# A change to a kernel

A Trainium2 kernel in raw Bass. Each change is traced through the code before it is run; then its result is given, and at the end why.

## The inputs

From the reference program:

~~~python
kernel_name = 'mk_hybrid_d1_jaxref_r8_7be352'
~~~

The reference program's inputs, by name, type and shape:

~~~text
L0_attn_a_x: float32 [2, 512, 256]
L0_attn_a_qkv: float32 [256, 768]
L0_attn_a_o_proj: float32 [256, 256]
L0_attn_a_gamma: float32 [256]
L0_attn_a_beta: float32 [256]
L0_attn_b_D_param: float32 [256]
L0_attn_b_log_dt: float32 [256]
L0_attn_b_A_real_log: float32 [256, 8]
L0_attn_b_A_imag: float32 [256, 8]
L0_attn_b_C_re: float32 [256, 8]
L0_attn_b_C_im: float32 [256, 8]
L0_ffn_gate_w: float32 [256, 768]
L0_ffn_up_w: float32 [256, 768]
L0_ffn_down_w: float32 [768, 256]
L0_ffn_gate_scale: float32 [768]
L0_ffn_up_scale: float32 [768]
L0_ffn_down_scale: float32 [256]
~~~

## The kernel

This version passes the check below. Parts that the changes do not touch are left out, as marked.

~~~python
from contextlib import ExitStack
import numpy as np
import concourse.bass as bass
from concourse import mybir
F32 = mybir.dt.float32
F16 = mybir.dt.float16
BF16 = mybir.dt.bfloat16
U32 = mybir.dt.uint32
I32 = mybir.dt.int32
ALU = mybir.AluOpType
ACT = mybir.ActivationFunctionType
AX_X = mybir.AxisListType.X
P = 128
# ... lines 14 to 24 left out
def hybrid_layer(nc, x, qkv, o_proj, gamma, beta, d_param, log_dt, a_real_log, a_imag, c_re, c_im,
                 gate_w, up_w, down_w, gate_scale, up_scale, down_scale, out):
    B, S, H = x.shape
    KEY = qkv.shape[1] // 3
    I = gate_w.shape[1]
    N = a_imag.shape[1]
    T = S // P
    C = H // P
    M = I // P
    K = B * T
    HN = C * N
    assert KEY == H and C == 2 and T == 4 and B == 2 and H * 2 == 512
    ctx = ExitStack()
    with ctx:
        def sb(name, shape, dt=F32):
            return ctx.enter_context(nc.sbuf_tensor(name, shape, dt))
        def sem(name):
            return ctx.enter_context(nc.semaphore(name))
        x_in = sb("x_in", [P, K, H])
        x_plus = sb("x_plus", [P, K, H])
        x1 = sb("x1", [P, K, H])
        x2 = sb("x2", [P, K, H])
        x3 = x_plus
        x4 = x_in
        normed = sb("normed", [P, K, H])
        h_rows = sb("h_rows", [P, T, H])
        scaled_down = sb("scaled_down", [P, K, H])
        qkv_sb = sb("qkv_sb", [P, C, 3 * KEY])
        wo_sb = sb("wo_sb", [P, C, H])
        w_turned = sb("w_turned", [P, 3, C, H])
        wqk = sb("wqk", [P, C, H])
        wvo = sb("wvo", [P, C, H])
        xn_cols = sb("xn_cols", [P, B, C, S])
        g_cols = sb("g_cols", [P, B, C, S])
        v_rows = sb("v_rows", [P, B, T, H])
        probs = sb("probs", [P, 2, S])
        probs_cols = sb("probs_cols", [P, 2, S])
        neg_max = sb("neg_max", [P, K])
        row_sum = sb("row_sum", [P, K])
        inv_sum = sb("inv_sum", [P, K])
        gate_raw = sb("gate_raw", [P, C, I])
        up_raw = sb("up_raw", [P, C, I])
        down_raw = sb("down_raw", [P, M, H])
# ... lines 68 to 72 left out
        down16 = sb("down16", [P, M, H], BF16)
        largest = sb("largest", [P, 4])
        beyond = sb("beyond", [P, 4])
        down_scale_all = sb("down_scale_all", [P, H])
        ident = sb("ident", [P, P])
# ... lines 78 to 81 left out
        neg_half = sb("neg_half", [P, K])
# ... lines 83 to 89 left out
        stats = sb("stats", [P, 4, K, 6])
        mean_var = sb("mean_var", [P, 4, K, 2])
        var_eps = sb("var_eps", [P, 5, K])
        rstd = sb("rstd", [P, 5, K])
        one_rstd = sb("one_rstd", [P, K])
        std = sb("std", [P, K])
        mean_rstd = sb("mean_rstd", [P, 4, K])
        neg_mean_rstd = sb("neg_mean_rstd", [P, 4, K])
        neg_x_plus = sb("neg_x_plus", [P, K])
# ... lines 99 to 104 left out
        FUSED = 4
        fused = sb("fused", [P, FUSED, S])
        f_head = sb("f_head", [P, M, S], F16)
        f_tail = sb("f_tail", [P, M, S], F16)
        s4d_in = sb("s4d_in", [P, 4, HN])
        e_in = sb("e_in", [P, HN + C])
        s4d = sb("s4d", [P, 40, HN + C])
        two_k = sb("two_k", [P, HN + C], I32)
        taps = sb("taps", [P, 2, C])
        taps_all = sb("taps_all", [P, 2, H])
# ... lines 115 to 121 stand in the diff
        a_loaded, c_loaded = sem("a_loaded"), sem("c_loaded")
# ... lines 123 to 129 stand in the diff
        scales_turned, scales_ready = sem("scales_turned"), sem("scales_ready")
        dve_step = sem("dve_step")
        stats_ready = [sem(f"stats_ready{n}") for n in range(4)]
        rstd_ready = [sem(f"rstd_ready{n}") for n in range(4)]
        shift_ready = [sem(f"shift_ready{n}") for n in range(4)]
        std_ready, z2_ready, conv_ready = sem("std_ready"), sem("z2_ready"), sem("conv_ready")
        z_ready, z_by_act, z_turned = sem("z_ready"), sem("z_by_act"), sem("z_turned")
        xn_by_act, xn_by_dve = sem("xn_by_act"), sem("xn_by_dve")
        w_turned_pe, w_turned_ready = sem("w_turned_pe"), sem("w_turned_ready")
        wqk_made, wvo_made, wqk_ready, wvo_ready = sem("wqk_made"), sem("wvo_made"), sem("wqk_ready"), sem("wvo_ready")
# ... lines 140 to 144 left out
        attn_made, x1_ready = sem("attn_made"), sem("x1_ready")
# ... lines 146 to 149 left out
        grid_ready, gate_up_ready, down_ready = sem("grid_ready"), sem("gate_up_ready"), sem("down_ready")
        down_rounded = sem("down_rounded")
# ... lines 152 to 158 left out
        tanh_in, tanh_out, trig_in, trig_out, magnitude_ready, taps_ready = sem("tanh_in"), sem("tanh_out"), sem("trig_in"), sem("trig_out"), sem("magnitude_ready"), sem("taps_ready")
# ... lines 160 to 187 left out
        BANK_WT, BANK_WQK, BANK_WVO, BANK_PARAMS, BANK_SCALES, BANK_NORMS = [4, 5, 3], 2, 3, 7, 4, 5
        BANK_Z = [[0, 1], [4, 5]]
        BANK_G = [[6, 7], [0, 1]]
        BANK_V = [[2, 3], [4, 5]]
        BANK_S, BANK_PT, BANK_O = [6, 7], [2, 3], [0, 1]
# ... lines 193 to 197 left out
        BANK_H, BANK_GATE, BANK_UP, BANK_DOWN = [4, 5], [6, 2], [7, 3], [0, 1]
# ... lines 199 to 203 left out
        def _(sp):
            def load_x(n):
                sp.dma_start(x_in[:, 2 * n:2 * n + 2, :], x_tiles[:, 2 * n:2 * n + 2, :]).then_inc(x_loaded[n], 16)
            def load_chunks(to, array, loaded):
                sp.dma_start(to, array.rearrange("(c p) n -> p c n", p=P)).then_inc(loaded, 16)
            def load_rows(to, vectors, loaded):
                at = 0
                for vector in vectors:
                    n = vector.shape[0] // P
                    sp.dma_start(to[at:at + n, :], vector.rearrange("(m p) -> m p", p=P)).then_inc(loaded, 16)
# ... lines 214 to 216 left out
            load_x(1)
            load_chunks(qkv_sb[:, :, KEY:2 * KEY], qkv[:, KEY:2 * KEY], k_loaded)
            load_rows(param_rows, (gamma, beta, log_dt, d_param), params_loaded)
            load_chunks(qkv_sb[:, :, 2 * KEY:], qkv[:, 2 * KEY:], v_loaded)
            load_x(2)
            load_x(3)
            load_chunks(wo_sb[:], o_proj, wo_loaded)
            load_rows(scale_rows, (gate_scale, up_scale), scales_loaded)
            load_chunks(gate_raw[:], gate_w, w_loaded[0])
# ... lines 226 to 237 stand in the diff
                sp.wait_ge(x4_by_pool, k + 2)
                store(slice(k, k + 2))
            sp.wait_ge(x4_by_dve, 2)
            store(slice(T, T + 2))
            for t in (2, 3):
                sp.wait_ge(x4_by_dve, t + 1)
                store(slice(T + t, T + t + 1))
            sp.wait_ge(out_stored, 16 * 5)
        @block.gpsimd
        def _(pool):
# ... lines 248 to 252 left out
            step(pool.memset(ident[:], 0.0))
            pool.affine_select(out=ident[:], in_=ident[:], compare_op=ALU.not_equal, fill=1.0, base=0,
# ... lines 255 to 259 left out
            def inverse_std(n, k, count=1, twice=False, negative_mean=False, with_std=False):
                pool.wait_ge(stats_ready[n], k + count)
                factor, eps = (1.0 + EPS, EPS * EPS) if twice else (1.0, EPS)
                mark(pool.tensor_scalar(var_eps[:, n, k:k + count], mean_var[:, n, k:k + count, 1], factor, eps, ALU.mult, ALU.add))
                if negative_mean:
                    mark(pool.tensor_scalar(mean_rstd[:, n, k:k + count], mean_var[:, n, k:k + count, 0], -1.0, 1.0,
                                            ALU.mult, ALU.mult))
                settle()
                power = pool.tensor_tensor(rstd[:, n, k:k + count], var_eps[:, n, k:k + count], neg_half[:, 0:count], ALU.pow)
                power.then_inc(rstd_ready[n], count)
                if not negative_mean:
                    return
                pool.wait_ge(rstd_ready[n], k + count)
                if with_std:
                    pool.tensor_tensor(std[:, k:k + count], var_eps[:, n, k:k + count], rstd[:, n, k:k + count],
                                       ALU.mult).then_inc(std_ready, count)
                pool.tensor_tensor(neg_mean_rstd[:, n, k:k + count], mean_rstd[:, n, k:k + count],
                                   rstd[:, n, k:k + count], ALU.mult).then_inc(shift_ready[n], count)
# ... lines 278 to 286 left out
            def taps_begin():
                pool.wait_ge(c_loaded, 32)
                pool.wait_ge(magnitude_ready, 1)
                pool.wait_ge(trig_out, 1)
                product(17, at(14), at(16))
                product(19, at(12), at(12))
                settle()
                mark(pool.tensor_scalar(at(18), at(17), 1.0, 1.0, ALU.add, ALU.mult))
                mark(pool.tensor_scalar(at(19), at(19), -2.0, 1.0, ALU.mult, ALU.mult))
                settle()
                product(22, at(18), at(11))
                settle()
                product(20, at(18), at(19))
                product(24, ci, at(22))
                settle()
                product(21, at(20), at(17), ALU.add)
                product(23, cr, at(22))
                settle()
                product(25, cr, at(21))
                product(26, ci, at(21))
                mark(pool.tensor_scalar(at(35), at(21), 1.0, 1.0, ALU.add, ALU.mult))
                settle()
            def taps_middle():
                product(25, at(25), at(24), ALU.subtract)
                product(26, at(23), at(26), ALU.add)
                settle()
                product(30, at(25), decay)
                product(31, at(26), omega)
                product(33, at(25), omega)
                product(34, at(26), decay)
                settle()
                product(32, at(31), at(30), ALU.subtract)
                product(34, at(33), at(34), ALU.add)
                settle()
                product(33, at(32), at(29))
                product(34, at(34), at(29))
                settle()
                product(35, at(35), at(33))
                product(36, at(34), at(22))
                settle()
                product(37, at(35), at(36), ALU.add)
                settle()
            def taps_end():
                parts = [s4d[:, n, 0:HN].rearrange("p (c n) -> p c n", c=C) for n in (33, 37)]
                width = N
                while width > 1:
                    width //= 2
                    for part in parts:
                        mark(pool.tensor_tensor(part[:, :, 0:width], part[:, :, 0:width], part[:, :, width:2 * width], ALU.add))
                    settle()
                mark(pool.tensor_scalar(s4d[:, 38, 0:C], parts[0][:, :, 0], 2.0, 1.0, ALU.mult, ALU.mult))
                settle()
                pool.tensor_tensor(taps[:, 0, :], s4d[:, 38, 0:C], d_params, ALU.add)
                pool.tensor_scalar(taps[:, 1, :], parts[1][:, :, 0], 2.0, 1.0, ALU.mult, ALU.mult).then_inc(taps_ready, 1)
            def constants():
# ... lines 342 to 349 left out
                pool.tensor_copy(ident16[:], ident[:]).then_inc(consts_ready, 1)
# ... lines 351 to 358 left out
            def round_weight(w, rounded, ready):
# ... lines 360 to 363 left out
                for part in pieces:
                    last = pool.tensor_tensor(flat(rounded)[:, part], lifted[w][:, part], grid[w][:, part], ALU.subtract)
                last.then_inc(ready, 1)
# ... lines 367 to 375 left out
            for k in range(0, T, 2):
                inverse_std(0, k, 2, twice=True)
            constants()
            for k in range(T, K, 2):
                inverse_std(0, k, 2, twice=True, negative_mean=True)
            round_weight(0, gate16, gate_up_ready)
            x_plus_scales()
            angle_squares()
            round_weight(1, up16, gate_up_ready)
            def tail(s, m):
                j = part_of(s, m)
                pool.wait_ge(f_head_ready, j + 1)
                pool.tensor_tensor(f_of(f_tail, j), fused_of(j), f_of(f_head, j), ALU.subtract).then_inc(f_tail_by_pool, 1)
            def add_x1(k):
                pool.wait_ge(down_read, k + 1)
                pool.tensor_tensor(x2[:, k, :], scaled_down[:, k, :], x1[:, k, :], ALU.add).then_inc(x2_by_pool, 1)
            def add_x3(k):
                pool.wait_ge(down_read, K + k + 1)
# ... lines 394 to 411 stand in the diff
                pool.tensor_scalar(down16[:, m, :], down_q[:, m, :], bound[:, 6, m:m + 1], 1.0, ALU.mult,
                                   ALU.mult).then_inc(down_ready, 1)
# ... lines 414 to 426 stand in the diff
            tail(2, 4)
            for t in range(T):
                lag_tap(t)
# ... lines 430 to 442 stand in the diff
            inverse_std(3, 6, 2, negative_mean=True)
            tail(4, 2)
            for k in range(T):
                add_x3(k)
            tail(5, 2)
        @block.scalar
        def _(act):
            def turned(w):
                act.wait_ge(w_turned_pe, w + 1)
                act.activation(w_turned[:, w, :, :].rearrange("p c n -> p (c n)"), psum[:, BANK_WT[w], :],
                               ACT.Copy).then_inc(w_turned_ready, 1)
            def xn_chunk(b):
                act.wait_ge(params_ready, 1)
                act.wait_ge(z_turned, C * b + 1)
                act.activation(xn_cols[:, b, 0, :], psum[:, BANK_Z[b][0], :], ACT.Identity, scale=gammas[:, 0:1],
                               bias=betas[:, 0:1]).then_inc(xn_by_act, 1)
            def g_part(b):
                act.wait_ge(g_made, C * b + 1)
                act.activation(g_cols[:, b, 0, :], psum[:, BANK_G[b][0], :], ACT.Copy,
                               scale=float(KEY) ** -0.5).then_inc(g_by_act, 1)
            def v_part(b):
                act.wait_ge(v_made, 2 * b + 1)
                act.activation(v_rows[:, b, 0:2, :].rearrange("p t n -> p (t n)"), psum[:, BANK_V[b][0], :],
                               ACT.Copy).then_inc(v_by_act, 1)
            act.dma_start(e_in[:, 0:HN].rearrange("p (c n) -> p c n", c=C),
                          a_real_log.rearrange("(c p) n -> p c n", p=P)).then_inc(a_loaded, 16)
            with nc.allow_non_contiguous_dma(reason="256 time steps, one per partition"):
# ... lines 470 to 477 left out
            act.activation(wqk[:].rearrange("p c n -> p (c n)"), psum[:, BANK_WQK, :], ACT.Copy).then_inc(wqk_ready, 1)
            xn_chunk(0)
            turned(2)
            for k in range(T, K):
# ... lines 482 to 486 left out
            act.activation(wvo[:].rearrange("p c n -> p (c n)"), psum[:, BANK_WVO, :], ACT.Copy).then_inc(wvo_ready, 1)
# ... lines 488 to 494 left out
            act.activation(scales[:], psum[:, BANK_SCALES, 0:2 * M], ACT.Copy).then_inc(scales_ready, 1)
# ... lines 496 to 506 left out
            def exp_scores(k):
# ... lines 508 to 511 left out
                act.activation(probs[:, k % 2, 0:W], psum[:, BANK_S[k % 2], 0:W], ACT.Exp,
                               bias=neg_max[:, k:k + 1], accum_out=row_sum[:, k:k + 1]).then_inc(probs_ready, 1)
            def copy_probs(k):
                W = P * (k % T + 1)
                act.wait_ge(probs_turned, k + 1)
                if k >= 2:
                    act.wait_ge(attn_made, k - 1)
                act.activation(probs_cols[:, k % 2, 0:W], psum[:, BANK_PT[k % 2], 0:W],
                               ACT.Copy).then_inc(probs_cols_ready, 1)
            def copy_h(s):
                for c in range(C):
                    act.wait_ge(h_turned, C * s + c + 1)
                    act.activation(h_head[:, c, cols(s)], psum[:, BANK_H[c], cols(s)], ACT.Copy).then_inc(h_head_ready, 1)
# ... lines 525 to 529 left out
            copy_probs(0)
            v_part(1)
            for k in range(T):
                add_norm(k)
            for k in range(2, K):
                exp_scores(k)
                copy_probs(k - 1)
                if k < 2 + T:
                    add_norm(k + 2)
                if k == 6:
# ... lines 540 to 547 stand in the diff
                if u >= 2:
                    act.wait_ge(fused_ready, u - 1)
                act.activation(gated[:, u % 2, cols(s)], psum[:, BANK_GATE[m % 2], cols(s)], ACT.Silu,
                               scale=gate_scales[:, m:m + 1]).then_inc(gated_ready, 1)
            def head(s, m):
                j = part_of(s, m)
                act.wait_ge(fused_ready, unit(s, PARTS[j][1][-1]) + 1)
                act.activation(f_of(f_head, j), fused_of(j), ACT.Copy).then_inc(f_head_ready, 1)
            def z_rows(k):
                act.wait_ge(shift_ready[2], k + 1)
                act.activation(normed[:, k, :], x2[:, k, :], ACT.Identity, scale=rstd[:, 2, k:k + 1],
# ... lines 559 to 564 stand in the diff
            normalise(1, 3)
            gate(0, 2)
            head(0, 0)
            gate(0, 3)
            gate(0, 4)
            head(0, 2)
            copy_h(1)
            gate(0, 5)
            gate(1, 0)
            head(0, 4)
            gate(1, 1)
            normalise(1, 4)
            normalise(1, 5)
            gate(1, 2)
            head(1, 0)
            gate(1, 3)
            normalise(1, 6)
# ... lines 582 to 603 stand in the diff
            head(2, 4)
            normalise(3, 2)
            normalise(3, 3)
            head(2, 5)
            copy_h(3)
            gate(3, 0)
            gate(3, 1)
            head(3, 0)
            gate(3, 2)
            head(3, 1)
            z_rows(4)
            z_rows(5)
            gate(3, 3)
            head(3, 2)
            z_rows(6)
            z_rows(7)
            gate(3, 4)
            head(3, 3)
            put_mean_back(0)
            put_mean_back(1)
            gate(3, 5)
            head(3, 4)
            normalise(3, 4)
            normalise(3, 5)
            head(3, 5)
            copy_h(4)
            gate(4, 0)
            gate(4, 1)
            gate(4, 2)
            head(4, 0)
            gate(4, 3)
# ... lines 635 to 638 left out
            gate(4, 4)
            head(4, 2)
            gate(4, 5)
            copy_h(5)
            gate(5, 0)
            head(4, 4)
            for m in range(1, 4):
                gate(5, m)
                if m % 2 == 0:
                    head(5, m - 2)
            gate(5, 4)
            head(5, 2)
            head(5, 4)
            gate(5, 5)
            head(5, 5)
        @block.vector
        def _(dve):
# ... lines 656 to 679 left out
            def xn_chunk(b):
                dve.wait_ge(params_ready, 1)
                dve.wait_ge(z_turned, C * b + 2)
                dve.tensor_scalar(xn_cols[:, b, 1, :], psum[:, BANK_Z[b][1], :], gammas[:, 1:2], betas[:, 1:2],
                                  ALU.mult, ALU.add).then_inc(xn_by_dve, 1)
            def g_chunk(b):
                dve.wait_ge(g_made, C * b + 2)
                dve.tensor_scalar(g_cols[:, b, 1, :], psum[:, BANK_G[b][1], :], float(KEY) ** -0.5, None,
                                  ALU.mult).then_inc(g_by_dve, 1)
            def v_half(b):
                dve.wait_ge(v_made, 2 * b + 2)
                dve.tensor_copy(v_rows[:, b, 2:4, :].rearrange("p t n -> p (t n)"),
                                psum[:, BANK_V[b][1], :]).then_inc(v_by_dve, 1)
# ... lines 693 to 709 left out
            def exp_times_dt():
                dve.wait_ge(omega_loaded, 16)
                for c in range(C):
                    dt = s4d[:, 7, HN + c:HN + c + 1]
                    cs = slice(N * c, N * c + N)
                    dve.tensor_scalar(s4d[:, 8, cs], s4d[:, 7, cs], dt, -1.0, ALU.mult, ALU.mult)
                    mark(dve.tensor_scalar(s4d[:, 13, cs], s4d_in[:, 1, cs], dt, None, ALU.mult))
                settle()
# ... lines 718 to 731 left out
            halves = [slice(M * H // 2 * n, M * H // 2 * (n + 1)) for n in range(2)]
            def lift_down():
                dve.wait_ge(grid_ready, 3)
                for part in halves:
                    mark(dve.tensor_tensor(flat(down_raw)[:, part], flat(down_raw)[:, part], grid[2][:, part], ALU.add))
            def lower_down():
                settle()
                for part in halves:
                    last = dve.tensor_tensor(flat(down_q)[:, part], flat(down_raw)[:, part], grid[2][:, part], ALU.subtract)
                last.then_inc(down_rounded, 1)
            def largest_weight(w):
                rounded = (gate16, up16, down_q)[w]
                mark(dve.tensor_reduce(largest[:, w:w + 1], flat(rounded), AX_X, ALU.max, apply_absolute_value=True))
            def mark_beyond():
                settle()
                step(dve.tensor_reduce(largest[:, 3:4], largest[:, 0:3], AX_X, ALU.max))
                dve.tensor_scalar(beyond[:, 0:1], largest[:, 3:4], FP8_LARGEST, None, ALU.is_gt).then_inc(beyond_ready, 1)
            def void_beyond():
                dve.wait_ge(beyond_summed, 1)
                dve.tensor_scalar(beyond[:, 1:2], psum[:, BANK_H[0], 0:1], 0.0, 3e38, ALU.is_gt,
                                  ALU.mult).then_inc(beyond_read, 1)
                dve.wait_ge(beyond_read, 1)
                step(dve.tensor_scalar(beyond[:, 2:3], beyond[:, 1:2], 3e38, None, ALU.mult))
                step(dve.tensor_tensor(beyond[:, 3:4], beyond[:, 2:3], beyond[:, 2:3], ALU.subtract))
                step(dve.tensor_scalar(down_scale_all[:], down_scale_all[:], beyond[:, 3:4], None, ALU.add))
            def read_norms():
                dve.wait_ge(norms_made, 1)
                mark(dve.tensor_scalar(bound[:, 0, :], psum[:, BANK_NORMS, 0:M], 2.26, 5e-4, ALU.mult, ALU.add))
                dve.tensor_scalar(bound[:, 1, :], psum[:, BANK_NORMS, M:2 * M], 2.26, 5e-4, ALU.mult,
# ... lines 761 to 771 left out
            def fit_powers():
                dve.wait_ge(bound_ready, 1)
                step(dve.tensor_scalar(bound[:, 5, :].bitcast(U32), bound[:, 4, :].bitcast(U32), 0x7F800000, None, ALU.bitwise_and))
                step(dve.tensor_scalar(bound[:, 6, :], bound[:, 5, :], 2.0**-80, 2.0**-14, ALU.max, ALU.mult))
                step(dve.reciprocal(bound[:, 7, :], bound[:, 6, :]))
                dve.tensor_tensor(up_scales_fit[:], up_scales, bound[:, 7, :], ALU.mult).then_inc(fit_ready, 1)
            def h_tails(s):
                for c in range(C):
                    dve.wait_ge(h_head_ready, C * s + c + 1)
                    dve.tensor_tensor(h_tail[:, c, cols(s)], psum[:, BANK_H[c], cols(s)], h_head[:, c, cols(s)],
                                      ALU.subtract).then_inc(h_tail_ready, 1)
            def row_max(k):
                dve.wait_ge(scores_made, k + 1)
                dve.tensor_reduce(neg_max[:, k:k + 1], psum[:, BANK_S[k % 2], 0:P * (k % T + 1)], AX_X, ALU.max,
                                  negate=True).then_inc(max_ready, 1)
            def attention_out(k):
# ... lines 788 to 791 left out
                dve.scalar_tensor_tensor(out=x1[:, k, :], in0=psum[:, BANK_O[k % 2], 0:H], scalar=inv_sum[:, k:k + 1],
                                         in1=x_plus[:, k, :], op0=ALU.mult, op1=ALU.add).then_inc(x1_ready, 1)
                dve.wait_ge(x1_ready, k + 1)
                tile_stats(1, [k], x1)
            first_stats(0)
            normalise((0, 1))
            first_stats(2)
            exp_reduce()
            normalise((2, 3))
# ... lines 801 to 840 stand in the diff
                k, t = j % K, j % T
                dve.wait_ge(down_made, j // 2 + 1)
                dve.tensor_tensor(scaled_down[:, k, :], psum[:, BANK_DOWN[t // 2], H * (t % 2):H * (t % 2) + H],
                                  down_scale_all[:], ALU.mult).then_inc(down_read, 1)
            def add_x1(k):
                dve.wait_ge(down_read, k + 1)
                dve.tensor_tensor(x2[:, k, :], scaled_down[:, k, :], x1[:, k, :], ALU.add).then_inc(x2_by_dve, 1)
            def x2_stats(first):
                dve.wait_ge(x2_by_dve, first // 2 + 1)
# ... lines 850 to 856 stand in the diff
                    dve.wait_ge(z2_ready, k + 1)
                    dve.scalar_tensor_tensor(out=x2_lag[:, t, :] if b else x3[:, k, :], in0=taps_all[:, 0, :],
                                             scalar=std[:, k:k + 1], in1=normed[:, k, :], op0=ALU.add,
                                             op1=ALU.mult).then_inc(conv_ready if b else x3_ready, 1)
            def x3_stats(first):
                if first < T:
                    dve.wait_ge(x3_ready, first + 2)
                else:
                    dve.wait_ge(x3_by_pool, first - T + 2)
                tile_stats(3, [first, first + 1], x3)
            def add_x3(k):
                dve.wait_ge(down_read, K + k + 1)
                dve.scalar_tensor_tensor(out=x4[:, k, :], in0=scaled_down[:, k, :], scalar=mean_var[:, 2, k, 0:1],
                                         in1=x3[:, k, :], op0=ALU.add, op1=ALU.add).then_inc(x4_by_dve, 1)
            def fuse(s, m):
# ... lines 872 to 876 left out
                dve.scalar_tensor_tensor(out=fused_at(s, m), in0=psum[:, BANK_UP[m % 2], cols(s)],
                                         scalar=up_scales_fit[:, m:m + 1], in1=gated[:, u % 2, cols(s)],
                                         op0=ALU.mult, op1=ALU.mult).then_inc(fused_ready, 1)
            def tail(s, m):
                j = part_of(s, m)
                dve.wait_ge(f_head_ready, j + 1)
                dve.tensor_tensor(f_of(f_tail, j), fused_of(j), f_of(f_head, j), ALU.subtract).then_inc(f_tail_by_dve, 1)
            def scale_down(ffn, first, count=2):
                for k in range(first, first + count):
                    ffn_scale(K * ffn + k)
            fuse(0, 0)
            fuse(0, 1)
            fuse(0, 2)
            tail(0, 0)
            fuse(0, 3)
# ... lines 892 to 928 stand in the diff
            scale_down(0, 4, 4)
            add_x1(5)
            fuse(3, 0)
            add_x1(7)
            x2_stats(4)
            fuse(3, 1)
            tail(3, 0)
            x2_stats(6)
# ... lines 937 to 945 stand in the diff
            h_tails(4)
            x3_stats(6)
            fuse(4, 0)
            scale_down(1, 0)
            fuse(4, 1)
            fuse(4, 2)
            scale_down(1, 2)
            tail(4, 0)
            fuse(4, 3)
            fuse(4, 4)
            h_tails(5)
            fuse(4, 5)
            fuse(5, 0)
            tail(4, 4)
# ... lines 960 to 962 left out
            tail(5, 0)
# ... lines 964 to 967 left out
            tail(5, 4)
            fuse(5, 5)
            tail(5, 5)
# ... lines 971 to 974 left out
        def _(pe):
            def column(bank, start, width):
                return psum[:, bank, start:start + width]
            pe.wait_ge(ident_ready, 1)
            def warm_up(times):
                for n in range(times):
                    pe.transpose(column(BANK_NORMS, 0, P), ident[:], ident[:])
            warm_up(WARM_UP)
            def turn_w(w, loaded):
                pe.wait_ge(loaded, 16)
                for kc in range(C):
                    for c in range(C):
                        last = pe.transpose(column(BANK_WT[w], kc * H + c * P, P),
                                            qkv_sb[:, c, w * KEY + kc * P:w * KEY + kc * P + P], ident[:])
                last.then_inc(w_turned_pe, 1)
            def fold(bank, left, right):
                for c in range(C):
                    for kc in range(C):
                        last = pe.matmul(column(bank, c * H, H), w_turned[:, left, kc, c * P:c * P + P], right(kc),
                                         start=(kc == 0), stop=(kc == C - 1))
                return last
            def turn_z(b, tiles=range(T)):
                for t in tiles:
                    pe.wait_ge(z_by_act if b else z_ready, t + 1)
                    for c in range(C):
                        turned = pe.transpose(column(BANK_Z[b][c], t * P, P), normed[:, T * b + t, c * P:c * P + P], ident[:])
                        if t == T - 1:
                            turned.then_inc(z_turned, 1)
            def make_g(b):
                pe.wait_ge(xn_by_act, b + 1)
                pe.wait_ge(xn_by_dve, b + 1)
                for j in range(C):
                    for c in range(C):
                        last = pe.matmul(column(BANK_G[b][j], 0, S), wqk[:, c, j * P:j * P + P], xn_cols[:, b, c, :],
                                         start=(c == 0), stop=(c == C - 1))
                    last.then_inc(g_made, 1)
            def make_v(b):
                for t in range(T):
                    for c in range(C):
                        last = pe.matmul(column(BANK_V[b][t // 2], H * (t % 2), H), xn_cols[:, b, c, t * P:t * P + P],
                                         wvo[:, c, :], start=(c == 0), stop=(c == C - 1))
                    if t % 2:
                        last.then_inc(v_made, 1)
# ... lines 1018 to 1021 left out
            pe.transpose(column(BANK_PARAMS, 0, 4 * C), param_rows[:], ident[0:4 * C, 0:4 * C]).then_inc(params_turned, 1)
# ... lines 1023 to 1033 left out
            def scores(k):
# ... lines 1035 to 1045 left out
                for j in range(C):
                    pe.matmul(column(BANK_S[k % 2], 0, W), g_cols[:, b, j, i * P:i * P + P], xn_cols[:, b, j, 0:W],
                              start=(j == 0), stop=(j == C - 1))
                pe.matmul(column(BANK_S[k % 2], i * P, P), ident16[:], mask[:], start=False, stop=True,
                          skip_group_check=True).then_inc(scores_made, 1)
            def turn_probs(k):
# ... lines 1052 to 1057 left out
                for t in range(k % T + 1):
                    last = pe.transpose(column(BANK_PT[k % 2], t * P, P), probs[:, k % 2, t * P:t * P + P], ident[:])
                last.then_inc(probs_turned, 1)
            def attend(k):
                b, i = tile_of[k]
                pe.wait_ge(probs_cols_ready, k + 1)
                if k == T:
                    pe.wait_ge(v_by_act, 2)
                    pe.wait_ge(v_by_dve, 2)
                if k >= 2:
                    pe.wait_ge(x1_ready, k - 1)
                for t in range(i + 1):
                    last = pe.matmul(column(BANK_O[k % 2], 0, H), probs_cols[:, k % 2, t * P:t * P + P],
                                     v_rows[:, b, t, :], start=(t == 0), stop=(t == i))
                last.then_inc(attn_made, 1)
            def channel_norms():
                pe.wait_ge(squares_ready, 2)
                pe.wait_ge(v_by_dve, 2)
                for w in range(2):
                    for m in range(M):
                        for c in range(C):
                            last = pe.matmul(column(BANK_NORMS, M * w + m, 1), square[w][:, c * I + m * P:c * I + m * P + P],
                                             ones16[:, 0:1], start=(c == 0), stop=(c == C - 1))
                last.then_inc(norms_made, 1)
            def turn_h(s, tiles, last=True):
# ... lines 1083 to 1088 left out
                for c in range(C):
                    for k in tiles:
                        turned = pe.transpose(column(BANK_H[c], k % T * P, P), h_rows[:, k % T, c * P:c * P + P], ident[:])
                    if last:
# ... lines 1093 to 1099 left out
            pe.transpose(column(BANK_SCALES, 0, 2 * M), scale_rows[:], ident[0:2 * M, 0:2 * M]).then_inc(scales_turned, 1)
            make_g(1)
            scores(1)
            turn_probs(0)
            pe.wait_ge(scales_ready, 1)
            make_v(1)
            for k in range(2, K):
                scores(k)
                attend(k - 2)
                turn_probs(k - 1)
                if k == 4:
                    channel_norms()
            pe.wait_ge(norms_read, 1)
# ... lines 1113 to 1119 stand in the diff
                for part, ready in ((h_head, h_head_ready), (h_tail, h_tail_ready)):
                    for c in range(C):
                        if m == 0 and w is gate16:
                            pe.wait_ge(ready, s * C + (c + 1))
                        last = pe.matmul(column(bank, cols(s).start, width), w[:, c, m * P:m * P + P], part[:, c, cols(s)],
                                         start=(part is h_head and c == 0), stop=(part is h_tail and c == C - 1))
                last.then_inc(made, 1)
            def gate_up(s, m):
                u = unit(s, m)
                if u >= 2:
                    pe.wait_ge(gated_ready, u - 1)
                project(s, m, gate16, BANK_GATE[m % 2], gate_made)
                if u >= 2:
                    pe.wait_ge(fused_ready, u - 1)
                project(s, m, up16, BANK_UP[m % 2], up_made)
            down_read_before = {2: 4, 3: 8, 4: 10, 5: 12}
            def down(s, m):
                j = part_of(s, m)
                if PARTS[j][2] == "pool":
                    pe.wait_ge(f_tail_by_pool, tails_by("pool", j))
                else:
# ... lines 1141 to 1148 stand in the diff
                    t = k % T
                    for part in (f_head, f_tail):
                        last = pe.matmul(column(BANK_DOWN[t // 2], H * (t % 2), H), part[:, m, t * P:t * P + P],
                                         down16[:, m, :], start=(m == 0 and t % 2 == 0 and part is f_head),
# ... lines 1153 to 1169 stand in the diff
            gate_up(1, 1)
            down(0, 4)
            down(0, 5)
            for m in range(2, 5):
                gate_up(1, m)
            down(1, 0)
            down(1, 1)
            gate_up(1, 5)
            turn_h(2, (4, 5), last=False)
            turn_h(2, (6, 7))
            down(1, 2)
            down(1, 3)
            gate_up(2, 0)
            down(1, 4)
# ... lines 1184 to 1190 stand in the diff
            turn_h(3, (0, 1), last=False)
            down(2, 3)
            turn_h(3, (2, 3))
            down(2, 4)
            down(2, 5)
            for m in range(M):
                gate_up(3, m)
                if m >= 3:
                    down(3, m - 3)
# ... lines 1200 to 1203 left out
            for m in range(4):
                gate_up(4, m)
            gate_up(4, 4)
# ... lines 1207 to 1209 left out
            gate_up(4, 5)
            gate_up(5, 0)
            down(4, 2)
            down(4, 3)
            gate_up(5, 1)
            down(4, 4)
            down(4, 5)
            for m in range(2, 5):
                gate_up(5, m)
            down(5, 0)
            down(5, 1)
            gate_up(5, 5)
# ... lines 1222 to 1225 left out
def kernel(L0_attn_a_x, L0_attn_a_qkv, L0_attn_a_o_proj, L0_attn_a_gamma, L0_attn_a_beta, L0_attn_b_D_param,
# ... lines 1227 to 1235 left out
    for name, value in zip(_INS, given):
        array = np.ascontiguousarray(value)
        arrays[f"in_{name}"] = array
        aps.append(nc.dram_tensor(f"in_{name}", array.shape, mybir.dt.from_np(array.dtype), kind="ExternalInput").ap())
    out = nc.dram_tensor("out", arrays["in_x"].shape, F32, kind="ExternalOutput").ap()
# ... lines 1241 to 1243 left out
~~~

## The check

Each version is built for the chip and then run in the instruction-level simulator with its race detector on. The run must end, and the outputs must be finite and agree with the reference within bounds. A version can fail by a data race, a semaphore race, a deadlock, NaN or inf, wrong values, a read of memory that it has not written, or a refusal by the build. The simulator fills memory that was never written with NaN and refuses most reads of bytes that still belong to an earlier tile. The race detector takes semaphore waits and drains, with what follows from them, as order. Queue order serves between TensorE's matmuls and transposes, except in the row-tile case below; on another engine it does not order a compute instruction's write after an earlier compute instruction's read, whatever the distance. It also counts as data races, when nothing orders them, two engines on one PSUM bank and 32-partition quadrant, reads included; two matmuls from different row tiles of one tiling mode into one bank and quadrant; and two Pool instructions in which different Q7 cores both read or both write the same 16 partitions, the cores being counted from each operand's start partition. A wait on an engine's compute instruction covers its earlier compute instructions. Most reads of SBUF or PSUM bytes last written under another tensor's name are refused, padding included.

## Change 1, to the kernel above

~~~diff
--- before.py
+++ after.py
@@ -115,7 +115,6 @@
         x_lag = sb("x_lag", [P, T, H])
         x2_lag = sb("x2_lag", [P, T, H])
         psum = ctx.enter_context(nc.psum_tensor("psum", [P, 8, 512], F32))
-        taps_dram = nc.dram_tensor("taps_dram", (2, H), F32)
         x_loaded = [sem(f"x_loaded{n}") for n in range(K // 2)]
         q_loaded, k_loaded, v_loaded, wo_loaded = sem("q_loaded"), sem("k_loaded"), sem("v_loaded"), sem("wo_loaded")
         params_loaded, scales_loaded = sem("params_loaded"), sem("scales_loaded")
@@ -123,7 +122,7 @@
         angle_ready, omega_loaded = sem("angle_ready"), sem("omega_loaded")
         w_loaded = [sem("gate_loaded"), sem("up_loaded"), sem("down_loaded")]
         down_scale_loaded = sem("down_scale_loaded")
-        taps_stored, taps_loaded, out_stored = sem("taps_stored"), sem("taps_loaded"), sem("out_stored")
+        taps_spread, taps_loaded, out_stored = sem("taps_spread"), sem("taps_loaded"), sem("out_stored")
         pool_step = sem("pool_step")
         ident_ready, consts_ready = sem("ident_ready"), sem("consts_ready")
         params_turned, params_ready = sem("params_turned"), sem("params_ready")
@@ -226,12 +225,6 @@
             load_chunks(up_raw[:], up_w, w_loaded[1])
             load_chunks(down_raw[:], down_w, w_loaded[2])
             sp.dma_start(down_scale_all[:], down_scale.partition_broadcast(P)).then_inc(down_scale_loaded, 16)
-            sp.wait_ge(taps_ready, 1)
-            with nc.allow_non_contiguous_dma(reason="256 taps, one per partition"):
-                for k in range(2):
-                    sp.dma_start(taps_dram.ap()[k].rearrange("(c p) -> p c", p=P), taps[:, k, :]).then_inc(taps_stored, 16)
-            sp.wait_ge(taps_stored, 32)
-            sp.dma_start(taps_all[:], taps_dram.ap().partition_broadcast(P)).then_inc(taps_loaded, 16)
             def store(tiles):
                 sp.dma_start(out_tiles[:, tiles, :], x4[:, tiles, :]).then_inc(out_stored, 16)
             for k in (0, 2):
@@ -394,18 +387,19 @@
                 pool.wait_ge(x3_whole, k + 1)
                 pool.tensor_tensor(x4[:, k, :], scaled_down[:, k, :], x3[:, k, :], ALU.add).then_inc(x4_by_pool, 1)
             def lag_tap(t):
-                pool.wait_ge(taps_loaded, 16)
+                pool.wait_ge(taps_loaded, 1)
                 pool.wait_ge(z2_ready, t + 1)
                 mark(pool.tensor_tensor(x_lag[:, t, :], normed[:, t, :], taps_all[:, 1, :], ALU.mult))
             def add_lag(t):
                 pool.wait_ge(conv_ready, t + 1)
                 pool.tensor_tensor(x3[:, T + t, :], x2_lag[:, t, :], x_lag[:, t, :], ALU.add).then_inc(x3_by_pool, 1)
+            taps_begin()
             inverse_std(1, 0, 2, negative_mean=True)
-            taps_begin()
+            taps_middle()
             pool.wait_ge(bound_squared, 1)
             pool.tensor_tensor(bound[:, 4, :], bound[:, 3, :], pos_half[:], ALU.pow).then_inc(bound_ready, 1)
             inverse_std(1, 2, 2, negative_mean=True)
-            taps_middle()
+            taps_end()
             pool.wait_ge(fit_ready, 1)
             pool.wait_ge(down_rounded, 1)
             for m in range(M):
@@ -414,13 +408,12 @@
             inverse_std(1, T, 2, negative_mean=True)
             tail(0, 2)
             inverse_std(1, T + 2, 2, negative_mean=True)
-            taps_end()
             add_x1(0)
             inverse_std(2, 0, 2, negative_mean=True, with_std=True)
             tail(1, 2)
-            inverse_std(3, 0, 2, negative_mean=True)
             add_x1(2)
             inverse_std(2, 2, 2, negative_mean=True, with_std=True)
+            inverse_std(3, 0, 2, negative_mean=True)
             tail(2, 1)
             tail(2, 3)
             inverse_std(3, 2, 2, negative_mean=True)
@@ -430,13 +423,13 @@
             add_x1(4)
             add_x1(6)
             inverse_std(2, 4, 2, negative_mean=True, with_std=True)
-            tail(3, 1)
-            inverse_std(2, 6, 2, negative_mean=True, with_std=True)
             settle()
             add_lag(0)
             add_lag(1)
+            inverse_std(2, 6, 2, negative_mean=True, with_std=True)
+            tail(3, 1)
+            inverse_std(3, 4, 2, negative_mean=True)
             tail(3, 3)
-            inverse_std(3, 4, 2, negative_mean=True)
             add_lag(2)
             add_lag(3)
             tail(3, 4)
@@ -540,8 +533,8 @@
                     normalise(1, 0)
                     normalise(1, 1)
             copy_h(0)
+            copy_probs(K - 1)
             act.activation(silu_table[:], params[:, 0:1], ACT.Silu)
-            copy_probs(K - 1)
             def gate(s, m):
                 u = unit(s, m)
                 act.wait_ge(gate_made, u + 1)
@@ -559,6 +552,10 @@
                                bias=neg_mean_rstd[:, 2, k:k + 1]).then_inc(z2_ready, 1)
             def put_mean_back(k):
                 act.activation(x3[:, k, :], x3[:, k, :], ACT.Identity, bias=mean_var[:, 2, k, 0:1]).then_inc(x3_whole, 1)
+            def spread_taps():
+                act.wait_ge(taps_spread, 1)
+                act.activation(taps_all[:].rearrange("p k h -> p (k h)"), psum[:, BANK_DOWN[1], :],
+                               ACT.Copy).then_inc(taps_loaded, 1)
             gate(0, 0)
             gate(0, 1)
             normalise(1, 2)
@@ -582,22 +579,23 @@
             normalise(1, 7)
             gate(1, 4)
             head(1, 2)
+            gate(1, 5)
+            spread_taps()
+            head(1, 4)
+            copy_h(2)
             z_rows(0)
             z_rows(1)
-            gate(1, 5)
-            head(1, 4)
-            copy_h(2)
             gate(2, 0)
             gate(2, 1)
             head(2, 0)
             gate(2, 2)
             head(2, 1)
+            z_rows(2)
+            z_rows(3)
+            gate(2, 3)
+            head(2, 2)
             normalise(3, 0)
             normalise(3, 1)
-            gate(2, 3)
-            head(2, 2)
-            z_rows(2)
-            z_rows(3)
             gate(2, 4)
             head(2, 3)
             gate(2, 5)
@@ -801,40 +799,36 @@
             dve.wait_ge(params_turned, 1)
             dve.tensor_copy(params[:], psum[:, BANK_PARAMS, 0:4 * C]).then_inc(params_ready, 1)
             exp_finish()
-            exp_times_dt()
             xn_chunk(0)
             first_stats(T)
             first_stats(T + 2)
+            exp_times_dt()
             reduce_angle()
             weight_grid(0)
             g_chunk(0)
             weight_grid(1)
             xn_chunk(1)
             weight_grid(2)
+            lift_down()
+            row_max(0)
             v_half(0)
-            row_max(0)
+            lower_down()
             g_chunk(1)
             row_max(1)
-            lift_down()
+            dve.wait_ge(gate_up_ready, 1)
+            largest_weight(0)
             magnitude()
             v_half(1)
             for k in range(2, K):
                 row_max(k)
-                if k == 2:
-                    lower_down()
-                if k == 3:
-                    dve.wait_ge(gate_up_ready, 1)
-                    largest_weight(0)
-                if k == 6:
-                    dve.wait_ge(gate_up_ready, 2)
-                    largest_weight(1)
                 if k == 5:
                     read_norms()
                     bound_gate_up()
+                if k == K - 1:
+                    fit_powers()
                 attention_out(k - 2)
+            h_tails(0)
             attention_out(K - 2)
-            h_tails(0)
-            fit_powers()
             attention_out(K - 1)
             dve.wait_ge(down_scale_loaded, 16)
             def ffn_scale(j):
@@ -850,7 +844,7 @@
                 dve.wait_ge(x2_by_pool, first // 2 + 1)
                 tile_stats(2, [first, first + 1], x2)
             def convolve(first):
-                dve.wait_ge(taps_loaded, 16)
+                dve.wait_ge(taps_loaded, 1)
                 for k in (first, first + 1):
                     b, t = tile_of[k]
                     dve.wait_ge(std_ready, k + 1)
@@ -892,37 +886,39 @@
             fuse(0, 4)
             h_tails(1)
             fuse(0, 5)
+            dve.wait_ge(gate_up_ready, 2)
+            largest_weight(1)
             fuse(1, 0)
             tail(0, 4)
-            dve.wait_ge(down_rounded, 1)
-            largest_weight(2)
             fuse(1, 1)
             scale_down(0, 0)
             add_x1(1)
             fuse(1, 2)
-            mark_beyond()
-            x2_stats(0)
             tail(1, 0)
             fuse(1, 3)
+            x2_stats(0)
             fuse(1, 4)
             fuse(1, 5)
             tail(1, 4)
             h_tails(2)
-            convolve(0)
-            x3_stats(0)
+            dve.wait_ge(down_rounded, 1)
+            largest_weight(2)
+            mark_beyond()
             fuse(2, 0)
             scale_down(0, 2)
             add_x1(3)
+            convolve(0)
             fuse(2, 1)
             x2_stats(2)
             tail(2, 0)
+            x3_stats(0)
             fuse(2, 2)
-            void_beyond()
             fuse(2, 3)
             convolve(2)
             x3_stats(2)
             tail(2, 2)
             fuse(2, 4)
+            void_beyond()
             fuse(2, 5)
             tail(2, 5)
             h_tails(3)
@@ -937,9 +933,9 @@
             fuse(3, 2)
             convolve(4)
             fuse(3, 3)
+            x3_stats(4)
             tail(3, 2)
             convolve(6)
-            x3_stats(4)
             fuse(3, 4)
             fuse(3, 5)
             tail(3, 5)
@@ -1113,7 +1109,6 @@
             turn_h(0, (0, 1))
             turn_probs(K - 1)
             attend(K - 2)
-            attend(K - 1)
             pe.wait_ge(gate_up_ready, 2)
             def project(s, m, w, bank, made):
                 width = cols(s).stop - cols(s).start
@@ -1141,8 +1136,10 @@
                     pe.wait_ge(f_tail_by_dve, tails_by("dve", j))
                 if s == 0:
                     pe.wait_ge(down_ready, m + 1)
-                if m == 0 and s <= 1:
+                if m == 0 and s == 0:
                     pe.wait_ge(x1_ready, K)
+                elif m == 0 and s == 1:
+                    pe.wait_ge(taps_loaded, 1)
                 elif m == 0:
                     pe.wait_ge(down_read, down_read_before[s])
                 for k in SUBS[s][1]:
@@ -1153,17 +1150,28 @@
                                          stop=(m == M - 1 and part is f_tail), skip_group_check=True)
                     if m == M - 1 and t % 2:
                         last.then_inc(down_made, 1)
+            def spread_taps():
+                pe.wait_ge(taps_ready, 1)
+                pe.wait_ge(x1_ready, K)
+                for k in range(2):
+                    for c in range(C):
+                        last = pe.matmul(column(BANK_DOWN[1], k * H + c * P, P), taps[:, k, c:c + 1].to_broadcast([P, P]),
+                                         ident[:], start=True, stop=True)
+                last.then_inc(taps_spread, 1)
             def sum_beyond():
                 pe.wait_ge(beyond_ready, 1)
                 pe.wait_ge(h_tail_ready, 3 * C)
                 pe.matmul(column(BANK_H[0], 0, 1), ones[:], beyond[:, 0:1], start=True, stop=True).then_inc(beyond_summed, 1)
-            for m in range(4):
+            gate_up(0, 0)
+            attend(K - 1)
+            for m in range(1, 4):
                 gate_up(0, m)
             turn_h(1, (2, 3))
             gate_up(0, 4)
             down(0, 0)
             down(0, 1)
             gate_up(0, 5)
+            spread_taps()
             gate_up(1, 0)
             down(0, 2)
             down(0, 3)
@@ -1184,7 +1192,7 @@
             down(1, 5)
             for m in range(1, M):
                 gate_up(2, m)
-                if m == 1:
+                if m == 3:
                     sum_beyond()
                 if m >= 3:
                     down(2, m - 3)
~~~

### Trace

1. The diff, in order.
- Declarations: `taps_dram` goes; `taps_stored` becomes `taps_spread`.
- SP: the wait on `taps_ready`, the DRAM round trip and its `taps_loaded` increments (16) go.
- Pool: `lag_tap` waits `taps_loaded` 1. `taps_begin`, `taps_middle` and `taps_end` each move earlier; `inverse_std(3, 0)`, `inverse_std(2, 6)`, `inverse_std(3, 4)` and `tail(3, 1)` move.
- ACT: `copy_probs(K - 1)` goes before the Silu table load; new `spread_taps` reads bank 1 into `taps_all`; it is called after `gate(1, 5)`; `z_rows` and `normalise(3, ...)` move.
- DVE: `exp_times_dt`, `lift_down`, `lower_down`, `largest_weight`, `fit_powers`, `h_tails(0)`, `mark_beyond`, `void_beyond`, `convolve` and some stats move; `convolve` waits `taps_loaded` 1.
- PE: `attend(K - 1)` goes after `gate_up(0, 0)`; `down(1, 0)` waits `taps_loaded` 1; new `spread_taps` writes bank 1 after `gate_up(0, 5)`; `sum_beyond` goes from m = 1 to m = 3.

2. Values of the new spread. The stationary operand is `taps[:, k, c:c+1].to_broadcast([P, P])` and the moving one `ident[:]`. Output element (m, n) is the sum over p of taps[p,k,c]·ident[p,n], which is taps[n,k,c] for every m. It lands in columns k·256 + c·128 + n. For k = 0, c = 0 that is columns 0-127, and for k = 1, c = 1 columns 384-511. ACT copies 512 columns to `taps_all` viewed as `p (k h)`, 2·256 = 512. The layout agrees. Each of the four matmuls has `start=True` and nothing accumulates; the Trainium skill (PSUM) states that such a start clears bits and not data, so the earlier columns survive.

3. Does bank 1 hold live data when the spread writes it? `BANK_DOWN[1]` is 1, as are `BANK_O[1]`, `BANK_Z[0][1]` and `BANK_G[1][1]`. `pe.wait_ge(x1_ready, K)` waits for DVE's reads of the attention outputs. The `down(0, m)` calls around it serve the first two tiles, t = 0 and 1, so `t // 2` = 0 and bank 0. Nothing live is overwritten there.

4. Who writes `taps` first? `taps_end` on Pool writes both halves. The increment of `taps_ready` is on the second write, and a wait on an engine's compute instruction covers its earlier compute instructions. `pe.wait_ge(taps_ready, 1)` closes this read.

5. Can Pool reach `taps_end` before PE needs it? Pool goes `taps_begin` (waits `c_loaded`, `magnitude_ready`, `trig_out`), `inverse_std(1, 0, 2)`, `taps_middle`, `bound_squared`, `inverse_std(1, 2, 2)`, `taps_end`. DVE reaches `magnitude()` after `gate_up_ready` 1, which Pool's `round_weight(0, ...)` gives earlier in Pool's order. The tile statistics and `bound_gate_up` come from the attention loop on DVE, which needs no taps. The producer of `trig_out` is in lines left out. On the printed lines `taps_ready` can arrive, and PE passes the spread.

6. Who increments `taps_loaded` now? The SP block held the only DMA increments, and they are gone. The remaining source is ACT's `act.activation(taps_all[:]..., ACT.Copy).then_inc(taps_loaded, 1)` in its `spread_taps`. Three consumers wait for 1: Pool `lag_tap`, DVE `convolve`, and PE in `down` at `elif m == 0 and s == 1: pe.wait_ge(taps_loaded, 1)`.

7. Does ACT reach that instruction before PE needs it? The ACT list after the change reads: `gate(1, 3)`, `normalise(1, 6)`, `normalise(1, 7)`, `gate(1, 4)`, `head(1, 2)`, `gate(1, 5)`, `spread_taps()`, `head(1, 4)`. So ACT must pass `gate(1, 5)` first. Its opening wait is `act.wait_ge(gate_made, u + 1)` with u = unit(1, 5). With six units per slice (M = 6 by the calls m = 0 to 5) that is u = 11, a wait for 12.

8. Where does the twelfth `gate_made` come from? `project` ends with one `last.then_inc(made, 1)` per call, so each `gate_up` adds one. Slice 0 gives 6 by `gate_up(0, 5)`. `gate_up(1, 0)` gives 7 and `gate_up(1, 1)` 8; the loop `for m in range(2, 5)` gives 9, 10 and 11. The PE lines then read `down(1, 0)`, `down(1, 1)`, `gate_up(1, 5)`. The twelfth increment stands behind `down(1, 0)` in PE's stream.

9. Does `down(1, 0)` really stop? Here m = 0 and s = 1, so the first branch (`s == 0`) fails and the `elif` waits for `taps_loaded` 1. At that moment it is 0. PE is held before `gate_up(1, 5)`; `gate_made` stays at 11; ACT is held in `gate(1, 5)` waiting for 12; `spread_taps` on ACT is behind it. The cycle is PE on `taps_loaded`, ACT on `gate_made`, each needing the other's later instruction.

10. Could anything let one side slip past? The Trainium skill (TensorE) says the only reordering is of weight loads ahead of in-flight matmuls, with the matmuls in program order, and ScalarE's queue is strict FIFO. A semaphore wait sits in each engine's own stream, so `gate_up(1, 5)` cannot overtake `down(1, 0)`'s wait, and the ACT copy cannot overtake its gate. No other instruction adds to `gate_made` or `taps_loaded` in the printed code. The cycle holds on every schedule. In the version before, the same place waited for `x1_ready` K, which ACT's `gate(1, 5)` does not gate.

11. Does some other fault come earlier? `attend(K - 1)` after `gate_up(0, 0)`: gate and up write banks 6 and 7, the score banks; `turn_probs(K - 1)` still precedes, though its waits are left out. DVE's `h_tails(0)` now precedes `attention_out(K - 2)`, and ACT's `copy_h(0)` precedes `copy_probs(K - 1)`, so `gate_up(0, 0)` gets its tails without needing the last attention tile. `lower_down` keeps its `settle()` after `lift_down`. The storage behind `down_q` is left out. No earlier failure shows in the printed lines.

12. The later moves. `sum_beyond` after `gate_up(2, 3)` with `void_beyond` after `fuse(2, 4)` is consistent in order, and `z_rows(0)` before `gate(2, 0)` has its statistics from `x2_stats(0)`. Neither `sum_beyond` and `void_beyond` nor `z_rows(0)` is reached.

13. Weighing: the spread's arithmetic, bank and first-write order hold, but PE's wait in `down(1, 0)` and ACT's `gate(1, 5)` placed ahead of `spread_taps()` wait on each other for ever. That is certain on every schedule, and the forecast is a deadlock.

Verdict before the run: it deadlocks (chance of passing: 3 in 100).

### Result

The version deadlocked.

~~~text
DeadlockException: Deadlock detected!
simulate(): machine quiescent with 40 timeline(s) still parked — deadlock:
  core 0 I-1004: parked on SemWait { wait: SyncWait { sync_type: semaphore, id: 189, ant_name: Some("gated_ready"), wait_mode: sem_ge_imm, wait_value: Some(12), wait_reg: None }, receive_overhead_ns: 11 }
  core 0 I-1675: parked on SemWait { wait: SyncWait { sync_type: semaphore, id: 119, ant_name: Some("taps_loaded"), wait_mode: sem_ge_imm, wait_value: Some(1), wait_reg: None }, receive_overhead_ns: 29 }
~~~

## Trying a fix

Steps 6 to 9 found this. `taps_loaded` 1 is PE's wait in `down(1, 0)`; `gated_ready` 12 is likely DVE's in `fuse(1, 5)`, fed by ACT's blocked `gate(1, 5)`. Only two of 40 timelines are printed. `spread_taps()` on ACT must precede `gate(1, 5)`.

~~~diff
--- before.py
+++ after.py
@@ -580,6 +580,6 @@
             gate(1, 4)
             head(1, 2)
+            spread_taps()
             gate(1, 5)
-            spread_taps()
             head(1, 4)
             copy_h(2)
~~~

ACT now needs only `gate_made` 11 before its copy, and PE gives that before `down(1, 0)`. `taps_spread` comes after `gate_up(0, 5)`, and `head(1, 2)` needs only units issued ahead of the wait. Counts and bank 1's contents stay the same. The later moves of `z_rows`, `convolve`, `x3_stats` and `sum_beyond` are consistent on the printed lines; a race or a wait in left-out lines, hidden until now, is the remaining risk. Chance of passing: 88 in 100.

The patched version passed the check.

The pass confirms that the patch cures the deadlock and that no second fault was behind it in the simulator; the patched version was not run on a chip. Nothing is given up but `gate(1, 5)` ahead of the copy. "must precede" is too strong: PE's `gate_up(1, 5)` before `down(1, 0)` breaks the ring too. "needs only `gate_made` 11" omits `fused_ready` 9 in `gate(1, 4)`. What `head(1, 2)` waits for was guessed from the left-out `PARTS`.

## Why change 1 failed

The rule, from the code, is that the increment a wait needs must not itself depend on that wait being passed, whether in the same stream or through waits on other engines. In the starting kernel SP's DMAs gave `taps_loaded` without waiting for ACT's `gate(1, 5)`, and `down(1, 0)` waited for `x1_ready`, K instead. A chip would hang too (not run): the Trainium skill on hangs names unsatisfiable semaphore waits.

The trace in hindsight. The forecast of a deadlock was right. Steps 7 to 9 decided it, and they hold.

Step 5 leaned on left-out lines for `trig_out`, step 11 for the waits in `turn_probs` and the storage of `down_q`, and step 3 took the tiles of `down(0, m)` as t = 0 and 1 without the printed tables. The pass of the patched version settles these doubts for the simulator, including that `taps_ready` arrives and that the outputs made with the spread's values agree with the reference within the bounds.

To carry over. When a semaphore's increment moves into another engine's in-order stream, or a new wait for it is added, list what that engine must pass before the increment, and check that no producer of those waits sits behind a wait for that increment, directly or through other engines.
